# Moving two second-half patch-embedding units ahead of the first attention pieces, with matching reordering of image loads, stores, bias adds and group statistics on all engines

A Trainium2 kernel in raw Bass, reviewed for correctness before it was run.

## The reference

~~~python
import numpy as np
import jax
import jax.numpy as jnp
def _softmax(x, axis=-1):
    return jax.nn.softmax(x, axis=axis)
def _gelu(x):
    return jax.nn.gelu(x, approximate=True)
def _silu(x):
    return jax.nn.silu(x)
def _sigmoid(x):
    return jax.nn.sigmoid(x)
def _layernorm(x, axis=-1, eps=1e-05):
    m = jnp.mean(x, axis=axis, keepdims=True)
    v = jnp.var(x, axis=axis, keepdims=True)
    return (x - m) / jnp.sqrt(v + eps)
def _scatter_add(tgt, idx, src, axis=0):
    return tgt.at[idx].add(src)
def _segment_sum(src, seg, n):
    return jax.ops.segment_sum(src, seg, n)
kernel_name = 'mk_early_fusion_d1_tok_img1024_r4_399f87'
def setup_inputs(seed: int=0):
    np.random.seed(seed)
    _w = jnp.asarray
    def _rec_inputs():
        import jax
        import jax.numpy as jnp
        _rk = jax.random.key(seed)
        x = -0.00016672 + 0.999947 * jax.random.normal(jax.random.fold_in(_rk, 1), (64, 3, 64, 64), jnp.float32)
        txt = -0.000497171 + 0.57724 * jax.random.normal(jax.random.fold_in(_rk, 2), (64, 77, 256), jnp.float32)
        return (x, txt)
    x, txt = _rec_inputs()
    def _L0_tok_setup():
        import jax, jax.numpy as jnp
        import numpy as np
        IMG = 96
        PATCH = 16
        CH = 3
        EMBED = 256
        PATCH_DIM = CH * PATCH * PATCH
        def _patchify(x):
            B, C, H, Wd = x.shape
            hp, wp = (H // PATCH, Wd // PATCH)
            p = x.reshape(B, C, hp, PATCH, wp, PATCH)
            p = p.transpose(0, 2, 4, 1, 3, 5)
            return p.reshape(B, hp * wp, C * PATCH * PATCH)
        key = jax.random.key(seed)
        kx, kw, kb, kc = jax.random.split(key, 4)
        x = jax.random.normal(kx, (64, CH, IMG, IMG), dtype=jnp.float32)
        bound = 1.0 / np.sqrt(PATCH_DIM)
        W = jax.random.uniform(kw, (PATCH_DIM, EMBED), minval=-bound, maxval=bound, dtype=jnp.float32)
        b = jax.random.uniform(kb, (EMBED,), minval=-bound, maxval=bound, dtype=jnp.float32)
        cls_token = jnp.zeros((1, 1, EMBED), dtype=jnp.float32)
        return {'x': x, 'W': W, 'b': b, 'cls_token': cls_token}
    _L0_tok_all = _L0_tok_setup()
    _L0_tok_in = {k: v for k, v in _L0_tok_all.items() if k in ('W', 'b', 'cls_token')}
    del _L0_tok_all
    def _L0_attn_setup():
        import jax, jax.numpy as jnp
        import numpy as np
        NUM_HEADS = 16
        key = jax.random.key(seed)
        ks = jax.random.split(key, 6)
        B, S, D = (2, 512, 256)
        x = jax.random.normal(ks[0], (B, S, D), dtype=jnp.float32)
        scale = 1.0 / np.sqrt(D)
        Wq = jax.random.normal(ks[1], (D, D), dtype=jnp.float32) * scale
        Wk = jax.random.normal(ks[2], (D, D), dtype=jnp.float32) * scale
        Wv = jax.random.normal(ks[3], (D, D), dtype=jnp.float32) * scale
        Wo = jax.random.normal(ks[4], (D, D), dtype=jnp.float32) * scale
        bo = jax.random.normal(ks[5], (D,), dtype=jnp.float32) * 0.01
        return {'x': x, 'Wq': Wq, 'Wk': Wk, 'Wv': Wv, 'Wo': Wo, 'bo': bo}
    _L0_attn_all = _L0_attn_setup()
    _L0_attn_in = {k: v for k, v in _L0_attn_all.items() if k in ('Wq', 'Wk', 'Wv', 'Wo', 'bo')}
    del _L0_attn_all
    def _L0_ffn_setup():
        import jax, jax.numpy as jnp
        import numpy as np
        B, T, C, H, E = (4, 512, 256, 512, 8)
        CAPACITY_FACTOR = 1.0
        key = jax.random.key(seed)
        ks = jax.random.split(key, 5)
        scale = 0.02
        return {'x': jax.random.normal(ks[0], (B, T, C), dtype=jnp.float32), 'Wg': jax.random.normal(ks[1], (E, C), dtype=jnp.float32) * scale, 'W1': jax.random.normal(ks[2], (E, H, C), dtype=jnp.float32) * scale, 'W2': jax.random.normal(ks[3], (E, C, H), dtype=jnp.float32) * scale, 'W3': jax.random.normal(ks[4], (E, H, C), dtype=jnp.float32) * scale}
    _L0_ffn_all = _L0_ffn_setup()
    _L0_ffn_in = {k: v for k, v in _L0_ffn_all.items() if k in ('Wg', 'W1', 'W2', 'W3')}
    del _L0_ffn_all
    return {'x': x, 'txt': txt, 'L0_tok_W': _L0_tok_in['W'], 'L0_tok_b': _L0_tok_in['b'], 'L0_tok_cls_token': _L0_tok_in['cls_token'], 'L0_attn_Wq': _L0_attn_in['Wq'], 'L0_attn_Wk': _L0_attn_in['Wk'], 'L0_attn_Wv': _L0_attn_in['Wv'], 'L0_attn_Wo': _L0_attn_in['Wo'], 'L0_attn_bo': _L0_attn_in['bo'], 'L0_ffn_Wg': _L0_ffn_in['Wg'], 'L0_ffn_W1': _L0_ffn_in['W1'], 'L0_ffn_W2': _L0_ffn_in['W2'], 'L0_ffn_W3': _L0_ffn_in['W3']}
def reference(x, txt, L0_tok_W, L0_tok_b, L0_tok_cls_token, L0_attn_Wq, L0_attn_Wk, L0_attn_Wv, L0_attn_Wo, L0_attn_bo, L0_ffn_Wg, L0_ffn_W1, L0_ffn_W2, L0_ffn_W3):
    import jax
    import jax.numpy as jnp
    def _L0_tok_ref(x, W, b, cls_token):
        import jax, jax.numpy as jnp
        import numpy as np
        IMG = 96
        PATCH = 16
        CH = 3
        EMBED = 256
        PATCH_DIM = CH * PATCH * PATCH
        def _patchify(x):
            B, C, H, Wd = x.shape
            hp, wp = (H // PATCH, Wd // PATCH)
            p = x.reshape(B, C, hp, PATCH, wp, PATCH)
            p = p.transpose(0, 2, 4, 1, 3, 5)
            return p.reshape(B, hp * wp, C * PATCH * PATCH)
        B = x.shape[0]
        patches = _patchify(x)
        proj = jnp.einsum('bnd,de->bne', patches, W) + b
        cls = jnp.broadcast_to(cls_token, (B, 1, cls_token.shape[-1]))
        return jnp.concatenate((cls, proj), axis=1)
    def _L0_attn_ref(x, Wq, Wk, Wv, Wo, bo):
        import jax, jax.numpy as jnp
        import numpy as np
        NUM_HEADS = 16
        B, S, D = x.shape
        H = NUM_HEADS
        hd = D // H
        def split_heads(t):
            return t.reshape(B, S, H, hd).transpose(0, 2, 1, 3)
        q = split_heads(x @ Wq)
        k = split_heads(x @ Wk)
        v = split_heads(x @ Wv)
        scores = jnp.einsum('bhsd,bhtd->bhst', q, k)
        causal = jnp.triu(jnp.ones((S, S), dtype=bool), k=1)
        scores = jnp.where(causal, -jnp.inf, scores)
        attn = jax.nn.softmax(scores * hd ** (-0.5), axis=-1)
        out = jnp.einsum('bhst,bhtd->bhsd', attn, v)
        out = out.transpose(0, 2, 1, 3).reshape(B, S, D)
        return out @ Wo + bo
    def _L0_ffn_ref(x, Wg, W1, W2, W3):
        import jax, jax.numpy as jnp
        import numpy as np
        B, T, C, H, E = (4, 512, 256, 512, 8)
        CAPACITY_FACTOR = 1.0
        b, t, c = x.shape
        e = Wg.shape[0]
        n = b * t
        capacity = max(1, int(CAPACITY_FACTOR * n / e))
        x_flat = x.reshape(n, c)
        scores = (x_flat @ Wg.T).T
        top_vals, token_idx = jax.lax.top_k(scores, capacity)
        token_w = jax.nn.softmax(top_vals, axis=-1)
        xg = x_flat[token_idx]
        h = jax.nn.silu(jnp.einsum('eic,ehc->eih', xg, W1)) * jnp.einsum('eic,ehc->eih', xg, W3)
        y = jnp.einsum('eih,ech->eic', h, W2) * token_w[..., None]
        out = jnp.zeros_like(x_flat).at[token_idx.reshape(-1)].add(y.reshape(-1, c))
        return out.reshape(b, t, c)
    h = _L0_tok_ref(x, L0_tok_W, L0_tok_b, L0_tok_cls_token)
    h = jnp.concatenate([h, txt], axis=1)
    h = h + _L0_attn_ref(_layernorm(h, axis=-1), L0_attn_Wq, L0_attn_Wk, L0_attn_Wv, L0_attn_Wo, L0_attn_bo)
    h = h + _L0_ffn_ref(_layernorm(h, axis=-1), L0_ffn_Wg, L0_ffn_W1, L0_ffn_W2, L0_ffn_W3)
    return h
_drawn_inputs = setup_inputs
def setup_inputs(seed=0):
    import zlib
    import numpy as np
    out = dict(_drawn_inputs(seed))
    spreads = {'L0_tok_cls_token': (0.0, 0.1)}
    factors = {'L0_attn_bo': 3.542,
     'L0_ffn_Wg': 8.0,
     'L0_ffn_W1': 8.0,
     'L0_ffn_W2': 8.0,
     'L0_ffn_W3': 8.0}
    for name, (base, spread) in spreads.items():
        noise = np.random.default_rng([zlib.crc32(name.encode()), seed]).standard_normal(out[name].shape)
        drawn = base * np.exp(spread * noise) if base else spread * noise
        out[name] = jnp.asarray(drawn.astype(out[name].dtype))
    for name, factor in factors.items():
        out[name] = (out[name] * factor).astype(out[name].dtype)
    return out
~~~

## The kernel before

This version passed the check below.

Parts that the change does not touch are left out, as marked.

~~~python
import concourse.bass as bass
from concourse import mybir
from contextlib import ExitStack
F32 = mybir.dt.float32
BF16 = mybir.dt.bfloat16
F16 = mybir.dt.float16
I32 = mybir.dt.int32
U32 = mybir.dt.uint32
ALU = mybir.AluOpType
ACT = mybir.ActivationFunctionType
AX = mybir.AxisListType
ITEMS, CHANNELS, IMAGE = 64, 3, 64
PATCH = 16
GRID = IMAGE // PATCH
PATCHES = GRID * GRID
PATCH_DIM = CHANNELS * PATCH * PATCH
TEXT = 77
DIM = 256
ROWS = 1 + PATCHES + TEXT
HEADS, HEAD = 16, 16
EXPERTS, HIDDEN = 8, 512
TOKENS = ITEMS * ROWS
CAPACITY = TOKENS // EXPERTS
EPS = 1e-5
P = 128
CHUNKS = DIM // P
PER = 4
GROUPS = ITEMS // PER
SPAN = PER * ROWS
LOOP = 8
MASKED = -1e30
ROW = DIM + EXPERTS
CUTS_IN = 4
ROUNDS, UNROLLED = 16, 4
TILES = -(-CAPACITY // P)
LAST = CAPACITY - (TILES - 1) * P
HALVES = ((0, 3), (3, TILES))
HM = HIDDEN // P
SEGS = P // EXPERTS
CUTS = [(c * P, min(P, SPAN - c * P)) for c in range(-(-SPAN // P))]
OWN_TOP, ROUTED = 3, 3 + 2 + 3 * ROUNDS + 3 + 16
QK_SCALE, V_SCALE, P_SCALE = 32.0, 64.0, 4096.0
PAIRS = HEADS // 2
VCOLS = 2 * HEAD + 1
SIDE = HEADS - 1
TAG = 64
class Step:
    def __init__(self, b, turn=None, stride=LOOP):
        self.b, self.turn, self.stride = b, turn, stride
    def n(self, f):
        v = f(self.b)
        return v if self.turn is None else v + (f(self.b + self.stride) - v) * self.turn
FIRST_STEPS, LAST_STEP = 2 * LOOP, 4 * (GROUPS - 1) + 13
LOOP_TURNS = GROUPS // 2 - 3
# ... lines 55 to 65 left out
    with eng.Fori(0, EXPERTS // 2 - 2) as turn:
        for e in range(2, 4):
            step(Step(e, turn, stride=2))
    for e in range(EXPERTS - 2, EXPERTS):
        step(Step(e))
SPLIT = ("q", "k", "v")
def pieces(b):
    g, k = divmod(b, PER)
    kinds = ([("gateT", g - 3, 0), ("q", g + 1, 0), ("q", g + 1, 1)],
             [("k", g + 1, 0), ("k", g + 1, 1)],
             [("x2T", g - 2, 0), ("x2T", g - 2, 1), ("v", g + 1, 0)],
             [("v", g + 1, 1), ("gate", g - 2, 0), ("xT", g + 2, 0), ("xT", g + 2, 1)])[k]
    return [t for t in kinds if 0 <= t[1] < GROUPS]
def ring_tiles(b):
    probs = [("probsT", b - 2, r) for r in range(4)] if 0 <= b - 2 < ITEMS else []
    attn = [("attnT", b - 4, 0)] if 0 <= b - 4 < ITEMS else []
    return probs[0:2] + pieces(b) + attn + probs[2:4]
UNITS = 2 * GRID
FIRST_PIECES = [(_kind, _g, _i) for _kind, _g in (("xT", 0), ("q", 0), ("k", 0), ("v", 0), ("xT", 1))
                for _i in range(2)]
RING_AT = {}
SPLIT_AT = {}
def unit_tile(u, i):
    return 2 * u + i + (len(FIRST_PIECES) if u >= UNITS // 2 else 0)
_n, _m = UNITS, 0
for _t in FIRST_PIECES + [_t for _b in range(LAST_STEP) for _t in ring_tiles(_b)]:
    RING_AT[_t] = _n
    _n += 1
    if _t == FIRST_PIECES[-1]:
        _n += UNITS
    if _t[0] in SPLIT:
        SPLIT_AT[_t] = _m
        _m += 1
def build(nc, x, txt, tok_W, tok_b, cls_token, Wq, Wk, Wv, Wo, bo, Wg, W1, W2, W3, out):
    out_rows = out.rearrange("b s c -> (b s) c")
    patch_rows = nc.dram_tensor("patch_rows", [ITEMS, PATCHES, DIM], F32).ap()
    stored = nc.dram_tensor("stored", [TOKENS, ROW], F32).ap()
    gate_rows = nc.dram_tensor("gate_rows", [EXPERTS, TOKENS], F32).ap()
    q_rows = nc.dram_tensor("q_rows", [2, DIM, SPAN], F16).ap()
    k_rows = nc.dram_tensor("k_rows", [2, DIM, SPAN], F16).ap()
    ctx = ExitStack()
    with ctx:
        def sb(name, shape, dt=F32):
            return ctx.enter_context(nc.sbuf_tensor(name, shape, dt))
        def sem(name):
            return ctx.enter_context(nc.semaphore(name))
        ident = sb("ident", [P, P])
        ident_b = sb("ident_b", [P, P], BF16)
        iota_f = sb("iota_f", [P, P])
        ARENA = 48000
        arena = sb("arena", [P, ARENA])
        class Carve:
            def __init__(self):
                self.at = 0
            def __call__(self, *shape, dt=F32, parts=P):
                n = 1
                for s in shape:
                    n *= s
                words = n if dt in (F32, I32, U32) else (n + 1) // 2
                ap = arena[0:parts, self.at:self.at + words]
                self.at += (words + 7) // 8 * 8
                assert self.at <= ARENA, self.at
                if dt != F32:
                    ap = ap.bitcast(dt)[:, 0:n]
                if len(shape) > 1:
                    names = "abcde"[:len(shape)]
                    ap = ap.rearrange(f"p ({' '.join(names)}) -> p {' '.join(names)}",
                                      **dict(zip(names[1:], shape[1:])))
                return ap
        at = Carve()
        h = at(ITEMS, DIM, parts=ROWS)
# ... lines 137 to 193 left out
        recip_all = rt(EXPERTS)
        slotT = [rt(len(CUTS), EXPERTS, SEGS) for _ in range(2)]
        tag = [rt(len(CUTS), SEGS) for _ in range(2)]
        tag_i = rt(3, len(CUTS), SEGS, dt=I32)
        onehot = rt(len(CUTS), SEGS, P, dt=BF16)
        match = rt(len(CUTS), SEGS, TILES)
        tagged = rt(len(CUTS), SEGS, 2, TILES, dt=BF16)
        number = rt(2, TILES)
        index = [rt(TILES, dt=U32) for _ in range(2)]
# ... lines 203 to 212 left out
        S = ctx.enter_context(nc.psum_tensor("S", [P, 4, 512], F32))
        R = [ctx.enter_context(nc.psum_tensor(f"R{i}", [P, 512], F32)) for i in range(2)]
        B6 = ctx.enter_context(nc.psum_tensor("B6", [P, 512], F32))
        B7 = ctx.enter_context(nc.psum_tensor("B7", [P, 512], F32))
# ... lines 217 to 256 left out
        XG_TILES, W_TILES = TILES // 2, 6
        EXPERT_TILES = XG_TILES + W_TILES
        def ring_tile(kind, which, i=0):
            n = RING_AT[(kind, which, i)]
            return n % 2, n // 2 + 1
        def wait_moved(eng, kind, s, which, i=0):
            eng.wait_ge(s_free[ring_tile(kind, which(s.b), i)[0]],
                        s.n(lambda b: ring_tile(kind, which(b), i)[1]))
        def filled(kind, which, i=0):
            return RING_AT[(kind, which, i)] + 1
        def ering(e, i):
            return W_TILES + e * EXPERT_TILES + i
        def in_register(eng, n):
            counts = [k if isinstance(k, int) else eng.to_reg(k) for k in n]
            eng.wait_ge(s_const, 1)
            return counts
        def tile_rows(t):
            return P if t < TILES - 1 else LAST
        @block.sync
        def _(sp):
            xv = x.rearrange("b c (g i) w -> b g c (i w)", g=GRID)
            n = ITEMS // 8
            def load_images(t):
                for c in range(CHANNELS):
                    sp.dma_start(images[t][:, c, :], xv[32 * t:32 * (t + 1), :, c, :]).then_inc(s_images[t], 16)
            def load_text(q):
                sp.dma_start(h[1 + PATCHES:ROWS, n * q:n * (q + 1), :],
                             txt[n * q:n * (q + 1)].rearrange("b s c -> s b c")).then_inc(s_text[q // 4], 16)
            load_images(0)
            sp.dma_start(tokw, tok_W.rearrange("(k p) e -> p k e", p=P)).then_inc(s_patchw, 16)
            sp.dma_start(tokb, tok_b.rearrange("(a e) -> a e", a=1).to_broadcast([P, DIM])).then_inc(s_patchw, 16)
            sp.dma_start(h[0:1, :, :], cls_token.to_broadcast([1, ITEMS, DIM])).then_inc(s_text[0], 16)
            for q in range(1):
                load_text(q)
            for w, dram in ((wq, Wq), (wk, Wk), (wv, Wv), (wo, Wo)):
                sp.dma_start(w, dram.rearrange("(k p) e -> p k e", p=P)).then_inc(s_weights, 16)
            sp.dma_start(wg_rows, Wg).then_inc(s_weights, 16)
            sp.dma_start(bo_rep, bo.rearrange("(a e) -> a e", a=1).to_broadcast([ROWS, DIM])
                         ).then_inc(s_weights, 16)
            by_row = patch_rows.rearrange("b (i j) e -> (b i) j e", i=GRID)
            def store_patches(u):
                t, j = divmod(u, GRID)
                sp.wait_ge(s_patch_sb, u + 1)
                sp.dma_start(by_row[P * t:P * (t + 1), j, :], patch_sb[u % 2]).then_inc(s_patch_out[u % 2], 16)
            def reload_patches(t):
                for i in range(2):
                    sp.wait_ge(s_patch_out[i], 16 * (t + 1) * GRID // 2)
                half = slice(ITEMS // 2 * t, ITEMS // 2 * (t + 1))
                sp.dma_start(h[1:1 + PATCHES, half, :], patch_rows[half].rearrange("b n e -> n b e")
                             ).then_inc(s_rows_in[t], 16)
            for u in range(UNITS // 2):
                store_patches(u)
                if 1 + u < 4:
                    load_text(1 + u)
                if u == 2:
                    load_images(1)
            reload_patches(0)
            for q in range(4, 8):
                load_text(q)
            def restack(kind, s, which, gpar, first=False):
                parts, rows = (q_parts, q_rows) if kind == "q" else (k_parts, k_rows)
                s_out, s_in, reads = (s_q_out, s_q_in, 4) if kind == "q" else (s_k_out, s_k_in, 8)
                split, read, written, scored = in_register(sp, [
                    s.n(lambda b: SPLIT_AT[(kind, which(b), 1)] + 1), s.n(lambda b: 16 * reads * which(b)),
                    s.n(lambda b: 32 * (which(b) + 1)), s.n(lambda b: 4 * PER * (which(b) - 1))])
                sp.wait_ge(s_split, split)
                if which(s.b) > 0:
                    sp.wait_ge(s_in, read)
                for i in range(2):
                    sp.dma_start(rows[i].rearrange("(c p) t -> p c t", p=P), parts[i]).then_inc(s_out, 16)
                sp.wait_ge(s_const, 1)
                sp.wait_ge(s_out, written)
                if which(s.b) >= 2:
                    sp.wait_ge(s_scores, scored)
                for mine in range(2):
                    for other in range(2):
                        if kind == "q":
                            p0 = 64 * other + 32 * mine
                            sp.dma_start(Q2[gpar][p0:p0 + 32],
                                         rows[mine].rearrange("(a p) t -> p a t", p=32)).then_inc(s_in, 16)
                        else:
                            for o in range(2):
                                p0 = 64 * mine + 32 * other + 16 * o
                                sp.dma_start(K2[gpar][p0:p0 + 16, :, o, :],
                                             rows[mine].rearrange("(a o p) t -> o p a t", o=2, p=16)[o]
                                             ).then_inc(s_in, 16)
            sp.wait_ge(s_const, 1)
            for kind, which, i in FIRST_PIECES:
                if kind in ("q", "k") and i == 1:
                    restack(kind, Step(0), lambda b: which, which % 2)
            for u in range(UNITS // 2, UNITS):
                store_patches(u)
            reload_patches(1)
            def step(s):
                b = s.b
                g, k = divmod(b, PER)
                if k == 0 and g + 1 < GROUPS:
                    restack("q", s, lambda b: b // PER + 1, (g + 1) % 2)
                if k == 0 and 0 <= g - 2 < GROUPS:
                    rows = bass.ds(s.n(lambda b: b - 2 * PER), PER)
                    sp.wait_ge(s_res, s.n(lambda b: b - 4))
                    sp.dma_start(out.rearrange("b s c -> s b c")[:, rows, :], h[:, rows, :]).then_inc(s_h_out, 16)
                if k == 0 and 0 <= g - 3 < GROUPS:
                    par = (g - 3) % 2
                    wait_moved(sp, "gateT", s, lambda b: b // PER - 3)
                    sp.dma_start(stored.rearrange("(b s) c -> s b c", s=ROWS)[
                        :, bass.ds(s.n(lambda b: b - 3 * PER), PER), :], xn2[par]).then_inc(s_stored[par], 16)
                if k == 1 and g + 1 < GROUPS:
                    restack("k", s, lambda b: b // PER + 1, (g + 1) % 2)
                if k == 3 and 0 <= g - 2 < GROUPS:
                    par = g % 2
                    wait_moved(sp, "gate", s, lambda b: b // PER - 2)
                    sp.dma_start(gate_rows[:, bass.ds(s.n(lambda b: (b // PER - 2) * SPAN), SPAN)], gate_sb[par]
# ... lines 370 to 392 left out
        def _(pool):
# ... lines 394 to 417 left out
                rows = h[:, bass.ds(g * PER, PER), :]
                pool.tensor_tensor(rows, rows, bo_rep.unsqueeze(1).to_broadcast([ROWS, PER, DIM]), ALU.add
                                   ).then_inc(s_bias, 1)
            def piece(kind, s, which, gpar, i):
                if kind not in SPLIT:
                    return
                n = SPLIT_AT[(kind, which(s.b), i)]
                pool.wait_ge(s_parted, s.n(lambda b: SPLIT_AT[(kind, which(b), i)] + 1))
                if kind == "v":
                    items = v[gpar][:, 2 * i:2 * i + 2]
                    high, low = items[:, :, :, 0:HEAD], items[:, :, :, HEAD:2 * HEAD]
                    whole = staged[n % 2][0:ROWS].rearrange("p (i h d) -> p i h d", i=2, d=HEAD)
                else:
                    high, low = ((q_parts if kind == "q" else k_parts)[j][:, i, :] for j in range(2))
                    whole = staged[n % 2][:, 0:SPAN]
                pool.tensor_tensor(low, whole, high, ALU.subtract).then_inc(s_split, 1)
            def group_pieces(s):
                for kind, which, i in pieces(s.b):
                    piece(kind, s, lambda b, lag=which - s.b // PER: b // PER + lag, which % 2, i)
            pool.wait_ge(s_weights, 16 * 6)
            for g in range(2):
                power(0, g + 1)
                for kind, which, i in FIRST_PIECES:
                    if which == g:
                        piece(kind, Step(0), lambda b: which, which % 2, i)
                add_bias(g, g + 1)
            def step(s):
                b = s.b
                g, k = divmod(b, PER)
                if k == 1 and 0 <= g - 2 < GROUPS:
                    power(1, s.n(lambda b: b // PER - 1))
                if k == 2 and g + 2 < GROUPS:
                    power(0, s.n(lambda b: b // PER + 3))
                group_pieces(s)
                if 0 <= b - 3 < ITEMS:
                    pool.wait_ge(s_unnormed, s.n(lambda b: b - 2))
                    pool.tensor_tensor(summed, unnormed[:, :, 0:HEAD], unnormed[:, :, HEAD:2 * HEAD], ALU.add
                                       ).then_inc(s_summed, 1)
                    pool.wait_ge(s_summed, s.n(lambda b: b - 2))
                    pool.wait_ge(s_recip, s.n(lambda b: b - 2))
                    if b - 3 > 0:
                        pool.wait_ge(s_ring, s.n(lambda b: filled("attnT", b - 4)))
                    pool.tensor_tensor(attn.rearrange("p (h d) -> p h d", d=HEAD), summed,
                                       recip.unsqueeze(2).to_broadcast([ROWS, HEADS, HEAD]), ALU.mult
                                       ).then_inc(s_norm, 1)
# ... lines 463 to 473 left out
            for i in range(2):
                pool.memset(slotT[i], -1.0)
                pool.memset(xg[i][:, TILES - 1, :], 0.0)
            pool.iota(tag_i[:, 0], pattern=[[P, len(CUTS)], [SPAN, SEGS]], base=0, channel_multiplier=1
                      ).then_inc(s_build2, 1)
            pool.wait_ge(s_build2, 1)
# ... lines 480 to 520 left out
            gather(Step(0), 0)
            gather(Step(0), 1)
            scatter(Step(0))
            with pool.Fori(0, EXPERTS // 2 - 1) as turn:
                for e in range(1, 3):
                    expert(Step(e, turn, stride=2))
            expert(Step(EXPERTS - 1))
        @block.scalar
        def _(act):
            def move(dst, src, bank):
                act.activation(dst, src, ACT.Copy).then_inc(s_free[bank], 1)
            def split(kind, s, which, i, high, whole, src, scale):
                act.activation(whole, src, ACT.Copy, scale=scale).then_inc(s_free[ring_tile(kind, which(s.b), i)[0]], 1)
                wait_moved(act, kind, s, which, i)
                act.activation(high, whole, ACT.Copy).then_inc(s_parted, 1)
            def move_patches(u):
                if u >= 2:
                    act.wait_ge(s_patch, u - 1)
                act.wait_ge(s_ring, unit_tile(u, 0) + 1)
                move(patchT[u % 2][:, 0:4, :], R[0][:, :].rearrange("p (k n) -> p k n", k=4), 0)
                act.wait_ge(s_ring, unit_tile(u, 1) + 1)
                move(patchT[u % 2][:, 4:6, :], R[1][:, 0:2 * P].rearrange("p (k n) -> p k n", k=2), 1)
            for u in range(UNITS // 2):
                move_patches(u)
            act.wait_ge(s_const, 1)
            def piece(kind, s, which, gpar, i):
                bank = ring_tile(kind, which(s.b), i)[0]
                if kind in ("q", "k") and i == 0 and which(s.b) > 0:
                    act.wait_ge(s_q_out if kind == "q" else s_k_out, s.n(lambda b: 32 * which(b)))
                if kind == "v" and i == 0 and which(s.b) >= 2:
                    act.wait_ge(s_pv, s.n(lambda b: 4 * PER * (which(b) - 1)))
                if kind == "gate" and which(s.b) >= 2:
                    act.wait_ge(s_gate_out[gpar], s.n(lambda b: 16 * (which(b) // 2)))
                act.wait_ge(s_ring, s.n(lambda b: filled(kind, which(b), i)))
                if kind == "xT":
                    move(xT[:, i, :], R[bank][:, 0:SPAN], bank)
                if kind in SPLIT:
                    n = SPLIT_AT[(kind, which(s.b), i)]
                    if n >= 2:
                        act.wait_ge(s_split, s.n(lambda b: SPLIT_AT[(kind, which(b), i)] - 1))
                if kind in ("q", "k"):
                    split(kind, s, which, i, (q_parts if kind == "q" else k_parts)[0][:, i, :],
                          staged[n % 2][:, 0:SPAN], R[bank][:, 0:SPAN], QK_SCALE)
                if kind == "v":
                    split(kind, s, which, i, v[gpar][:, 2 * i:2 * i + 2, :, 0:HEAD],
# ... lines 566 to 568 left out
                    move(x2T[:, i, :], R[bank][:, 0:SPAN], bank)
                if kind == "gate":
                    move(gate_sb[gpar], R[bank][0:EXPERTS, 0:SPAN], bank)
                if kind == "gateT":
                    move(xn2[gpar][:, :, DIM:ROW],
                         R[bank][0:ROWS, 0:PER * EXPERTS].rearrange("p (i e) -> p i e", i=PER), bank)
            def norm_row(norm, g, dst, count, i):
                if i == 0:
                    act.wait_ge(s_rstd[norm], count)
                ins = act.activation(dst[:, i, 0:DIM], h[:, g * PER + i, :], ACT.Identity,
                                     bias=shift[norm][:, i:i + 1], scale=rstd[norm][:, i:i + 1])
                if i == PER - 1:
                    ins.then_inc(s_normed[norm], 1)
            act.wait_ge(s_text[0], 16 * 5)
            act.wait_ge(s_rows_in[0], 16)
            for kind, which, i in FIRST_PIECES:
                if kind == "xT" and i == 0:
                    if which > 0:
                        act.wait_ge(s_ring, filled("xT", 0, 1))
                    for j in range(PER):
                        norm_row(0, which, xn, which + 1, j)
                piece(kind, Step(0), lambda b: which, which % 2, i)
            for u in range(UNITS // 2, UNITS):
                move_patches(u)
            def group_pieces(s):
                for kind, which, i in pieces(s.b):
                    piece(kind, s, lambda b, lag=which - s.b // PER: b // PER + lag, which % 2, i)
            def step(s):
                b = s.b
                def turned(r):
                    if 0 <= b - 2 < ITEMS:
                        if b - 2 > 0:
                            act.wait_ge(s_pv, s.n(lambda b: 4 * (b - 3) + r + 1))
                        act.wait_ge(s_ring, s.n(lambda b: filled("probsT", b - 2, r)))
                        act.activation(probT[0][:, r], R[ring_tile("probsT", b - 2, r)[0]][0:ROWS, 0:SPAN]
                                       .rearrange("p (j t) -> p j t", j=4), ACT.Copy, scale=P_SCALE
                                       ).then_inc(s_high, 1)
                def row(i):
                    g, k = divmod(b, PER)
                    if k == 1 and 0 <= g - 2 < GROUPS:
                        if i == 0 and g - 2 >= 2:
                            act.wait_ge(s_stored[g % 2], s.n(lambda b: 16 * ((b // PER - 2) // 2)))
                        norm_row(1, s.n(lambda b: b // PER - 2), xn2[g % 2], s.n(lambda b: b // PER - 1), i)
                    if k == 2 and g + 2 < GROUPS:
                        if i == 0:
# ... lines 614 to 644 left out
            def weights(s, first):
                par = (s.b + 1) % 2
                for i in range(W_TILES):
                    act.wait_ge(s_ering, s.n(lambda e: ering(e, XG_TILES + i + 1)))
                    src = R[ering(s.b, XG_TILES + i) % 2]
                    if i < 4:
                        dst = (w1T if i < 2 else w3T)[par][:, i % 2, :]
                        emove(i, dst, src[:, :])
                    else:
                        emove(i, w2T[par][:, 2 * (i - 4):2 * (i - 4) + 2, :],
                              src[:, :].rearrange("p (m c) -> p m c", m=2))
# ... lines 656 to 683 left out
                                   scale=token_w[par][0:n, t:t + 1]).then_inc(s_y_sb, 1)
            run_experts(act, expert)
        @block.vector
        def _(dve):
            def gather_columns(t):
                dve.wait_ge(s_images[t], 16 * CHANNELS)
                for c in range(CHANNELS):
                    last = dve.tensor_copy(
                        columns[t][:, c].rearrange("p j (i w) -> p j i w", i=PATCH),
                        images[t][:, c, :].rearrange("p (i j w) -> p j i w", i=PATCH, j=GRID))
                last.then_inc(s_columns, 1)
            def add_patch_bias(u):
                dve.wait_ge(s_patch, u + 1)
                if u >= 2:
                    dve.wait_ge(s_patch_out[u % 2], 16 * (u // 2))
                dve.tensor_tensor(patch_sb[u % 2], (B6, B7)[u % 2][:, 0:DIM], tokb, ALU.add
                                  ).then_inc(s_patch_sb, 1)
            gather_columns(0)
            dve.wait_ge(s_patchw, 32)
            for u in range(UNITS // 2):
                add_patch_bias(u)
            gather_columns(1)
            def norm_stats(norm, g, count, later=True):
                for i in range(PER):
                    last = dve.bn_stats(stats[norm][:, i, :], h[:, g * PER + i, :])
                last.then_inc(s_stats[norm], 1)
                before, count = in_register(dve, [count - 1, count])
                dve.wait_ge(s_stats[norm], count)
                if later:
                    dve.wait_ge(s_normed[norm], before)
                for i in range(PER):
                    last = dve.bn_aggr(mean_var[norm][:, i, :], stats[norm][:, i, :])
                last.then_inc(s_aggr[norm], 1)
                dve.wait_ge(s_aggr[norm], count)
                dve.tensor_scalar(minus_mean[norm], mean_var[norm][:, :, 0], -1.0, None, ALU.mult)
                dve.tensor_scalar(spread[norm], mean_var[norm][:, :, 1], EPS, None, ALU.add
                                  ).then_inc(s_var[norm], 1)
            dve.wait_ge(s_text[0], 16 * 5)
            dve.wait_ge(s_rows_in[0], 16)
            dve.wait_ge(s_const, 1)
            for g in range(2):
                norm_stats(0, g, g + 1, later=g > 0)
            for u in range(UNITS // 2, UNITS):
                add_patch_bias(u)
            dve.wait_ge(s_wgT, 1)
            dve.tensor_copy(wgT, B6[:, 0:CHUNKS * EXPERTS].rearrange("p (c e) -> p c e", c=CHUNKS)
                            ).then_inc(s_wgT_sb, 1)
            def step(s):
                b = s.b
                def scores(r):
                    return S[0:ROWS, r, 0:SPAN].rearrange("p (j t) -> p j t", j=4)
                def largest(r):
                    if b < ITEMS:
                        dve.wait_ge(s_scores, s.n(lambda b: 4 * b + r + 1))
                        dve.tensor_reduce(top[:, r, :], scores(r), AX.X, ALU.max).then_inc(s_max, 1)
                def turned(r):
                    if 0 <= b - 2 < ITEMS:
                        bank = ring_tile("probsT", b - 2, r)[0]
                        dve.wait_ge(s_high, s.n(lambda b: 4 * (b - 2) + r + 1))
                        dve.scalar_tensor_tensor(probT[1][:, r], R[bank][0:ROWS, 0:SPAN]
                                                 .rearrange("p (j t) -> p j t", j=4), P_SCALE, probT[0][:, r],
                                                 ALU.mult, ALU.subtract).then_inc(s_free[bank], 1)
                def less_largest(r):
                    if b < ITEMS:
                        dve.wait_ge(s_max, s.n(lambda b: 4 * b + r + 1))
# ... lines 749 to 753 left out
                if b == 2:
                    for i in range(2):
                        dve.wait_ge(s_patch_out[i], 16 * UNITS // 2)
                if b == 8:
                    dve.wait_ge(s_text[1], 16 * 4)
# ... lines 759 to 866 left out
            for i in range(2):
                dve.wait_ge(s_slotT, len(CUTS) * (i + 1))
                for c, (t0, n) in enumerate(CUTS):
                    last = dve.tensor_copy(slotT[i][0:n, c].rearrange("p e s -> p (e s)"),
                                           S[0:n, i, c * P:(c + 1) * P])
            then(last)
            def one_hots(s, ahead):
# ... lines 874 to 877 left out
                row_of = slotT[1][:, :, bass.ds(at_e, 1), :].rearrange("p c a s -> p c (a s)")
                shape = [P, len(CUTS), SEGS]
                dve.tensor_tensor(match, tile_of.unsqueeze(3).to_broadcast(shape + [TILES]),
                                  iota_f[:, 0:TILES].unsqueeze(1).unsqueeze(1).to_broadcast(shape + [TILES]),
# ... lines 882 to 919 left out
        def _(pe):
            def ring_free(kind, s, which, i):
                pe.wait_ge(s_free[ring_tile(kind, which(s.b), i)[0]],
                           s.n(lambda b: ring_tile(kind, which(b), i)[1] - 1))
            def turn_patches(u):
                t, j = divmod(u, GRID)
                if u % GRID == 0:
# ... lines 927 to 930 left out
                    for k in range(4 * i, min(4 * i + 4, PATCH_DIM // P)):
                        c, half = divmod(k, 2)
                        last = pe.transpose(R[i][:, P * (k % 4):P * (k % 4 + 1)],
                                            columns[t][:, c, j, P * half:P * (half + 1)], ident[:, :])
                    last.then_inc(s_ring, 1)
            def project_patches(u):
                for i in range(2):
                    pe.wait_ge(s_free[i], unit_tile(u, i) // 2 + 1)
                if u >= 2:
                    pe.wait_ge(s_patch_sb, u - 1)
                for k in range(PATCH_DIM // P):
                    last = pe.matmul((B6, B7)[u % 2][:, 0:DIM], patchT[u % 2][:, k, :], tokw[:, k, :],
                                     start=(k == 0), stop=(k == PATCH_DIM // P - 1))
                last.then_inc(s_patch, 1)
            pe.wait_ge(s_const, 1)
            turn_patches(0)
            pe.wait_ge(s_patchw, 32)
            def patches(units):
                for u in units:
                    if u + 1 in units:
                        turn_patches(u + 1)
                    project_patches(u)
            patches(range(UNITS // 2))
            pe.wait_ge(s_weights, 16 * 6)
            def also_moved(kind, s, which, next_bank):
                for i in range(2 if kind != "gate" else 1):
                    if ring_tile(kind, which(s.b), i)[0] != next_bank:
                        wait_moved(pe, kind, s, which, i)
            def piece(kind, s, which, gpar, i):
                bank = ring_tile(kind, which(s.b), i)[0]
                dst = R[bank]
                if kind in ("xT", "x2T"):
                    norm, rows = (0, xn) if kind == "xT" else (1, xn2[gpar])
                    pe.wait_ge(s_normed[norm], s.n(lambda b: which(b) + 1))
                    ring_free(kind, s, which, i)
                    for j in range(PER):
                        last = pe.transpose(dst[:, ROWS * j:ROWS * (j + 1)], rows[:, j, P * i:P * (i + 1)],
                                            ident[0:ROWS, 0:ROWS])
                if kind in ("q", "k"):
                    w = wq if kind == "q" else wk
                    also_moved("xT", s, which, bank)
                    ring_free(kind, s, which, i)
                    for k in range(CHUNKS):
                        last = pe.matmul(dst[:, 0:SPAN], w[:, k, P * i:P * (i + 1)], xT[:, k, :],
                                         start=(k == 0), stop=(k == CHUNKS - 1))
# ... lines 976 to 979 left out
                            last = pe.matmul(dst[0:ROWS, DIM * j:DIM * (j + 1)],
                                             xT[:, k, ROWS * (2 * i + j):ROWS * (2 * i + j + 1)], wv[:, k, :],
                                             start=(k == 0), stop=(k == CHUNKS - 1))
                if kind == "gate":
                    also_moved("x2T", s, which, bank)
                    ring_free(kind, s, which, i)
                    for k in range(CHUNKS):
                        last = pe.matmul(dst[0:EXPERTS, 0:SPAN], wgT[:, k, :], x2T[:, k, :],
                                         start=(k == 0), stop=(k == CHUNKS - 1))
                if kind == "gateT":
                    router, free = in_register(pe, [s.n(lambda b: ring_tile("gate", which(b))[1]),
                                                    s.n(lambda b: ring_tile("gateT", which(b))[1] - 1)])
                    if ring_tile("gate", which(s.b))[0] != bank:
                        pe.wait_ge(s_free[1 - bank], router)
                    pe.wait_ge(s_free[bank], free)
                    for j in range(PER):
                        last = pe.transpose(dst[0:ROWS, EXPERTS * j:EXPERTS * (j + 1)],
                                            gate_sb[gpar][:, ROWS * j:ROWS * (j + 1)],
                                            ident[0:EXPERTS, 0:EXPERTS])
                last.then_inc(s_ring, 1)
            for kind, which, i in FIRST_PIECES:
                piece(kind, Step(0), lambda b: which, which % 2, i)
            turn_patches(UNITS // 2)
            patches(range(UNITS // 2, UNITS))
            pe.wait_ge(s_patch_sb, UNITS)
            for c in range(CHUNKS):
                last = pe.transpose(B6[:, c * EXPERTS:(c + 1) * EXPERTS], wg_rows[:, c * P:(c + 1) * P],
                                    ident[0:EXPERTS, 0:EXPERTS])
            last.then_inc(s_wgT, 1)
            pe.wait_ge(s_wgT_sb, 1)
            def group_pieces(s):
                for kind, which, i in pieces(s.b):
                    piece(kind, s, lambda b, lag=which - s.b // PER: b // PER + lag, which % 2, i)
            def step(s):
                b = s.b
                def scores(ahead, r):
                    b = s.b + ahead
                    if b >= ITEMS:
                        return
                    gpar, item = b // PER % 2, b % PER
                    if item == 0 and r == 0:
                        pe.wait_ge(s_q_in, s.n(lambda b: 16 * 4 * ((b + ahead) // PER + 1)))
                        pe.wait_ge(s_k_in, s.n(lambda b: 16 * 8 * ((b + ahead) // PER + 1)))
                    if b > 0:
                        pe.wait_ge(s_sub, s.n(lambda b: 4 * (b + ahead) - 3 + r))
                    pe.matmul(S[0:ROWS, r, 0:SPAN], ident_b[0:ROWS, 0:ROWS],
# ... lines 1026 to 1032 left out
                def turn(r):
                    if not 0 <= b - 2 < ITEMS:
                        return
                    if r == 0:
                        pe.wait_ge(s_exp, s.n(lambda b: b - 1))
# ... lines 1038 to 1043 left out
                def outputs(behind, r):
                    b = s.b - behind
                    if not 0 <= b < ITEMS:
                        return
                    wait_moved(pe, "probsT", s, lambda b: b - behind, r)
                    gpar, item = b // PER % 2, b % PER
# ... lines 1050 to 1055 left out
                    for j in range(4):
                        head = 4 * r + j
                        dst = B7[0:ROWS, 0:VCOLS] if head == SIDE else \
                            B6[0:ROWS, VCOLS * head:VCOLS * (head + 1)]
                        for part in range(2):
# ... lines 1061 to 1098 left out
            def ering_tile(s, i):
                if s.b >= 0 or i - XG_TILES >= 2:
                    pe.wait_ge(s_emoved, s.n(lambda e: ering(e, i - 1)))
                return R[ering(s.b, i) % 2]
            def weights(s, tiles=range(W_TILES)):
                par = (s.b + 1) % 2
                if tiles[0] == 0:
                    pe.wait_ge(s_raw[par], s.n(lambda e: 48 * ((e + 1) // 2 + 1)))
                for i in tiles:
                    dst = ering_tile(s, XG_TILES + i)
                    for m in range(4):
                        if i < 4:
                            src = (w1_raw if i < 2 else w3_raw)[par][:, m, P * (i % 2):P * (i % 2 + 1)]
                        else:
                            hm = 2 * (i - 4) + m // 2
                            src = w2_raw[par][:, m % 2, P * hm:P * (hm + 1)]
# ... lines 1115 to 1140 left out
            def list_tokens(s, ahead):
                pe.wait_ge(s_onehot, s.n(lambda e: e + ahead + 1))
                if s.b + ahead > 0:
                    pe.wait_ge(s_number, s.n(lambda e: e + ahead))
                for c in range(len(CUTS)):
                    for g in range(SEGS):
                        last = pe.matmul(B7[:, DIM:DIM + 2 * TILES], onehot[:, c, g, :],
                                         tagged[:, c, g].rearrange("p a t -> p (a t)"),
                                         start=(c == 0 and g == 0), stop=(c == len(CUTS) - 1 and g == SEGS - 1))
                last.then_inc(s_list, 1)
            pe.wait_ge(s_dve, ROUTED)
            list_tokens(Step(0), 0)
            def expert(s):
# ... lines 1154 to 1181 left out
                for t in range(TILES):
                    n = tile_rows(t)
                    if t in (HALVES[0][0], HALVES[1][0]):
                        pe.wait_ge(s_hT, s.n(lambda e: 2 * HM * e + HM * (1 if t == 0 else 2)))
                    if t >= 2:
                        pe.wait_ge(s_y_sb, s.n(lambda e: TILES * e + t - 1))
# ... lines 1188 to 1192 left out
_INS = ['x', 'txt', 'L0_tok_W', 'L0_tok_b', 'L0_tok_cls_token', 'L0_attn_Wq', 'L0_attn_Wk', 'L0_attn_Wv',
        'L0_attn_Wo', 'L0_attn_bo', 'L0_ffn_Wg', 'L0_ffn_W1', 'L0_ffn_W2', 'L0_ffn_W3']
_OUTS = [((ITEMS, ROWS, DIM), 'float32')]
def kernel(**inputs):
# ... lines 1197 to 1202 left out
    for name in _INS:
        a = _np.ascontiguousarray(inputs[name])
        arrays[f"in_{name}_dram"] = a
        args.append(nc.dram_tensor(f"in_{name}_dram", a.shape, _mybir.dt.from_np(a.dtype), kind="ExternalInput").ap())
    for i, (shape, dtype) in enumerate(_OUTS):
        dt = _mybir.dt.from_np(_np.dtype(dtype))
        args.append(nc.dram_tensor(f"out_{i}_dram", shape, dt, kind="ExternalOutput").ap())
    build(nc, *args)
    r = _run(nc, [arrays], core_ids=[0])
    return r.results[0]["out_0_dram"]
~~~

## The change

The start-up phase embeds the image patches in eight units, four per half of the items. The first four used to run before the first attention group's pieces and the other four after them. The change introduces `EARLY_UNITS = 6`, so units 4 and 5 also run ahead of those pieces and fill time when TensorE would wait for the first half's rows to return. The second half's images are loaded earlier, ring tile numbers are shifted to match, and the vector, pool and sync streams are reordered so that the extra bias adds and stores fit around the first group's statistics.

~~~diff
--- before.py
+++ after.py
@@ -84,16 +84,17 @@
 FIRST_PIECES = [(_kind, _g, _i) for _kind, _g in (("xT", 0), ("q", 0), ("k", 0), ("v", 0), ("xT", 1))
                 for _i in range(2)]
 RING_AT = {}
 SPLIT_AT = {}
+EARLY_UNITS = 6
 def unit_tile(u, i):
-    return 2 * u + i + (len(FIRST_PIECES) if u >= UNITS // 2 else 0)
-_n, _m = UNITS, 0
+    return 2 * u + i + (len(FIRST_PIECES) if u >= EARLY_UNITS else 0)
+_n, _m = 2 * EARLY_UNITS, 0
 for _t in FIRST_PIECES + [_t for _b in range(LAST_STEP) for _t in ring_tiles(_b)]:
     RING_AT[_t] = _n
     _n += 1
     if _t == FIRST_PIECES[-1]:
-        _n += UNITS
+        _n += 2 * (UNITS - EARLY_UNITS)
     if _t[0] in SPLIT:
         SPLIT_AT[_t] = _m
         _m += 1
 def build(nc, x, txt, tok_W, tok_b, cls_token, Wq, Wk, Wv, Wo, bo, Wg, W1, W2, W3, out):
@@ -285,10 +286,10 @@
             load_images(0)
             sp.dma_start(tokw, tok_W.rearrange("(k p) e -> p k e", p=P)).then_inc(s_patchw, 16)
             sp.dma_start(tokb, tok_b.rearrange("(a e) -> a e", a=1).to_broadcast([P, DIM])).then_inc(s_patchw, 16)
             sp.dma_start(h[0:1, :, :], cls_token.to_broadcast([1, ITEMS, DIM])).then_inc(s_text[0], 16)
-            for q in range(1):
-                load_text(q)
+            load_images(1)
+            load_text(0)
             for w, dram in ((wq, Wq), (wk, Wk), (wv, Wv), (wo, Wo)):
                 sp.dma_start(w, dram.rearrange("(k p) e -> p k e", p=P)).then_inc(s_weights, 16)
             sp.dma_start(wg_rows, Wg).then_inc(s_weights, 16)
             sp.dma_start(bo_rep, bo.rearrange("(a e) -> a e", a=1).to_broadcast([ROWS, DIM])
@@ -307,11 +308,11 @@
             for u in range(UNITS // 2):
                 store_patches(u)
                 if 1 + u < 4:
                     load_text(1 + u)
-                if u == 2:
-                    load_images(1)
             reload_patches(0)
+            for u in range(UNITS // 2, EARLY_UNITS):
+                store_patches(u)
             for q in range(4, 8):
                 load_text(q)
             def restack(kind, s, which, gpar, first=False):
                 parts, rows = (q_parts, q_rows) if kind == "q" else (k_parts, k_rows)
@@ -343,9 +344,9 @@
             sp.wait_ge(s_const, 1)
             for kind, which, i in FIRST_PIECES:
                 if kind in ("q", "k") and i == 1:
                     restack(kind, Step(0), lambda b: which, which % 2)
-            for u in range(UNITS // 2, UNITS):
+            for u in range(EARLY_UNITS, UNITS):
                 store_patches(u)
             reload_patches(1)
             def step(s):
                 b = s.b
@@ -436,8 +437,9 @@
                     piece(kind, s, lambda b, lag=which - s.b // PER: b // PER + lag, which % 2, i)
             pool.wait_ge(s_weights, 16 * 6)
             for g in range(2):
                 power(0, g + 1)
+            for g in range(2):
                 for kind, which, i in FIRST_PIECES:
                     if which == g:
                         piece(kind, Step(0), lambda b: which, which % 2, i)
                 add_bias(g, g + 1)
@@ -539,9 +541,9 @@
                 act.wait_ge(s_ring, unit_tile(u, 0) + 1)
                 move(patchT[u % 2][:, 0:4, :], R[0][:, :].rearrange("p (k n) -> p k n", k=4), 0)
                 act.wait_ge(s_ring, unit_tile(u, 1) + 1)
                 move(patchT[u % 2][:, 4:6, :], R[1][:, 0:2 * P].rearrange("p (k n) -> p k n", k=2), 1)
-            for u in range(UNITS // 2):
+            for u in range(EARLY_UNITS):
                 move_patches(u)
             act.wait_ge(s_const, 1)
             def piece(kind, s, which, gpar, i):
                 bank = ring_tile(kind, which(s.b), i)[0]
@@ -587,9 +589,9 @@
                         act.wait_ge(s_ring, filled("xT", 0, 1))
                     for j in range(PER):
                         norm_row(0, which, xn, which + 1, j)
                 piece(kind, Step(0), lambda b: which, which % 2, i)
-            for u in range(UNITS // 2, UNITS):
+            for u in range(EARLY_UNITS, UNITS):
                 move_patches(u)
             def group_pieces(s):
                 for kind, which, i in pieces(s.b):
                     piece(kind, s, lambda b, lag=which - s.b // PER: b // PER + lag, which % 2, i)
@@ -702,8 +704,9 @@
             dve.wait_ge(s_patchw, 32)
             for u in range(UNITS // 2):
                 add_patch_bias(u)
             gather_columns(1)
+            add_patch_bias(UNITS // 2)
             def norm_stats(norm, g, count, later=True):
                 for i in range(PER):
                     last = dve.bn_stats(stats[norm][:, i, :], h[:, g * PER + i, :])
                 last.then_inc(s_stats[norm], 1)
@@ -722,9 +725,12 @@
             dve.wait_ge(s_rows_in[0], 16)
             dve.wait_ge(s_const, 1)
             for g in range(2):
                 norm_stats(0, g, g + 1, later=g > 0)
-            for u in range(UNITS // 2, UNITS):
+                if g == 0:
+                    for u in range(UNITS // 2 + 1, EARLY_UNITS):
+                        add_patch_bias(u)
+            for u in range(EARLY_UNITS, UNITS):
                 add_patch_bias(u)
             dve.wait_ge(s_wgT, 1)
             dve.tensor_copy(wgT, B6[:, 0:CHUNKS * EXPERTS].rearrange("p (c e) -> p c e", c=CHUNKS)
                             ).then_inc(s_wgT_sb, 1)
@@ -949,9 +955,9 @@
                 for u in units:
                     if u + 1 in units:
                         turn_patches(u + 1)
                     project_patches(u)
-            patches(range(UNITS // 2))
+            patches(range(EARLY_UNITS))
             pe.wait_ge(s_weights, 16 * 6)
             def also_moved(kind, s, which, next_bank):
                 for i in range(2 if kind != "gate" else 1):
                     if ring_tile(kind, which(s.b), i)[0] != next_bank:
@@ -998,10 +1004,10 @@
                                             ident[0:EXPERTS, 0:EXPERTS])
                 last.then_inc(s_ring, 1)
             for kind, which, i in FIRST_PIECES:
                 piece(kind, Step(0), lambda b: which, which % 2, i)
-            turn_patches(UNITS // 2)
-            patches(range(UNITS // 2, UNITS))
+            turn_patches(EARLY_UNITS)
+            patches(range(EARLY_UNITS, UNITS))
             pe.wait_ge(s_patch_sb, UNITS)
             for c in range(CHUNKS):
                 last = pe.transpose(B6[:, c * EXPERTS:(c + 1) * EXPERTS], wg_rows[:, c * P:(c + 1) * P],
                                     ident[0:EXPERTS, 0:EXPERTS])
~~~

## The check

The check is the build for the chip, then a run in the instruction-level simulator with its race detector on. The run must end, and the outputs must be finite and agree with the reference within bounds. The ways it can end:

A. it passes
B. a data race: two accesses to the same memory (SBUF, PSUM or DRAM) that nothing orders, a PSUM bank conflict among them
C. a semaphore race: a wait that different increments can meet, or an increment or clear that is not ordered with a wait and can change what the wait sees
D. deadlock or hang: instructions wait on each other for ever, whether the build finds the cycle, the simulator stops, or the run times out
E. NaN or inf turns up in an output or on the way
F. wrong values: finite, but they differ from the reference by more than the check allows
G. a read of memory that was never written or still holds another tile's data, or an access out of bounds
H. the build refuses the kernel: no space, an operand or instruction that the hardware rules do not allow, or a check of the builder such as low-precision accumulation
I. the chip stops the program with an error

## The review, before the run

**Ring numbering.** `UNITS` is 8 and `FIRST_PIECES` has 10 entries.
- Units 0 to 5 take tiles 0 to 11, the first pieces take 12 to 21, and units 6 and 7 take 22 to 25.
- The steps start at 26, as before. Every offset is even, so `n % 2` still gives the same bank.
- ACT moves tiles in the same order: six units, the pieces, two units. `s_ring` and `s_free` counts agree.

**patch_sb and patch_rows.**
- `add_patch_bias(4)` waits for `s_patch_out[0]` at 32, and unit 5 waits for `s_patch_out[1]` at 32. Units 0 to 3 supply both.
- `reload_patches(0)` waits for 32 on each, and the stores of units 4 and 5 come after it on SP. `reload_patches(1)` waits for 64. Safe.

**B6 and B7.** `project_patches(u)` waits for `s_patch_sb` at `u - 1`, so the bias add of unit u-2 has read the bank. Safe.

**Pool order.** `power(0, 2)` now precedes the group 0 splits. By its count it needs group 1's statistics.
- Those wait for `s_normed[0]` at 1, which ACT raises after group 0's norm rows, before any split wait.
- No cycle shows here, although the body of `power` is not shown.

**images[1].** `load_images(1)` now runs at the start, where it used to follow `store_patches(2)`. The carving is not shown. If `images[1]` shared bytes with `images[0]` or `columns[0]`, this would race. The separate list entries and `s_images[t]` semaphores suggest that it does not.

**columns and the TensorE look-ahead.** This place deserves the least trust. `patches` turns one unit ahead:

`if u + 1 in units: turn_patches(u + 1)`, followed by `project_patches(u)`.

With `range(UNITS // 2)`, unit 4 was not in the range, so `project_patches(3)` ran with no turn before it. With `range(EARLY_UNITS)` the PE order becomes turn 3, project 2, **turn 4, project 3**, turn 5, project 4, project 5.

Unit 4 is the first unit of the second half. `turn_patches(4)` has t = 1, j = 0 and reads `columns[1]`. The body of `if u % GRID == 0:` is not shown. It must be the wait on `s_columns` for `t + 1`, here 2, because this is where a new half's columns are first read and `gather_columns` increments `s_columns` once per half.

The second increment comes from DVE, whose order is:

`for u in range(UNITS // 2): add_patch_bias(u)`, then `gather_columns(1)`, then `add_patch_bias(UNITS // 2)`.

`add_patch_bias(3)` begins with `dve.wait_ge(s_patch, u + 1)`, which is 4. Only `project_patches` raises `s_patch`, once per unit. The values are:
- PE has finished project 0, 1 and 2, so `s_patch` = 3. It stands in turn 4 waiting for `s_columns` ≥ 2.
- DVE has finished bias adds 0, 1 and 2 and waits for `s_patch` ≥ 4. `gather_columns(1)` is behind that wait, so `s_columns` = 1.
- The fourth `s_patch` increment is in `project_patches(3)`, behind the PE wait.

PE waits for DVE and DVE waits for PE. The Trainium skill's "TensorE: Matmul & The Clock Gate" says matmuls keep program order and only weight loads are pulled ahead, so project 3 cannot overtake turn 4. VectorE is strictly first-in, first-out.

The other engines pile up behind. ACT's `move_patches(4)` wants `s_ring` ≥ 9 while it stands at 8. SP's `store_patches(3)` wants `s_patch_sb` ≥ 4 while it stands at 3.

The early `load_images(1)` does not help, because the data is in SBUF but the gather is never reached. The cycle would open if `gather_columns(1)` came before `add_patch_bias(3)`, or if the look-ahead stopped at the half boundary.

If the hidden line held no wait, turn 4 would read `columns[1]` before `gather_columns(1)` fills it.

**Numerics, shapes, dtypes.** No operand changes, so nothing new arises.

A 3%, B 3%, C 1%, D 90%, E 0.5%, F 0.5%, G 1%, H 0.5%, I 0.5%.

Forecast: D.

## The result

The version deadlocked.

~~~text
DeadlockException: Deadlock detected!
simulate(): machine quiescent with 19 timeline(s) still parked — deadlock:
  core 0 I-1245: parked on SemWait { wait: SyncWait { sync_type: semaphore, id: 117, ant_name: Some("s_ring"), wait_mode: sem_ge_imm, wait_value: Some(9), wait_reg: None }, receive_overhead_ns: 8 }
  core 0 I-1247: parked on DeviceAcquire { device: Engine { engine: Activation, component: WAIT_STAGE }, role: OTHER, parts: DeviceParts { mask: 65535, mode: 0 } }
  core 0 I-1249: parked on DeviceAcquire { device: Engine { engine: Activation, component: WAIT_STAGE }, role: OTHER, parts: DeviceParts { mask: 65535, mode: 0 } }
  core 0 I-3286: parked on SemWait { wait: SyncWait { sync_type: semaphore, id: 111, ant_name: Some("s_patch"), wait_mode: sem_ge_imm, wait_value: Some(4), wait_reg: None }, receive_overhead_ns: 11 }
  core 0 I-529: parked on SemWait { wait: SyncWait { sync_type: semaphore, id: 142, ant_name: Some("s_var0"), wait_mode: sem_ge_imm, wait_value: Some(1), wait_reg: None }, receive_overhead_ns: 35 }
  core 0 I-531: parked on DeviceAcquire { device: Engine { engine: Pool, component: WAIT_STAGE }, role: OTHER, parts: DeviceParts { mask: 65535, mode: 0 } }
  core 0 I-533: parked on DeviceAcquire { device: Engine { engine: Pool, component: WAIT_STAGE }, role: OTHER, parts: DeviceParts { mask: 65535, mode: 0 } }
  core 0 I-535: parked on DeviceAcquire { device: Engine { engine: Pool, component: WAIT_STAGE }, role: OTHER, parts: DeviceParts { mask: 65535, mode: 0 } }
  core 0 I-537: parked on DeviceAcquire { device: Engine { engine: Pool, component: WAIT_STAGE }, role: OTHER, parts: DeviceParts { mask: 65535, mode: 0 } }
  core 0 I-539: parked on DeviceAcquire { device: Engine { engine: Pool, component: WAIT_STAGE }, role: OTHER, parts: DeviceParts { mask: 65535, mode: 0 } }
  core 0 I-541: parked on DeviceAcquire { device: Engine { engine: Pool, component: WAIT_STAGE }, role: OTHER, parts: DeviceParts { mask: 65535, mode: 0 } }
  core 0 I-543: parked on DeviceAcquire { device: Engine { engine: Pool, component: WAIT_STAGE }, role: OTHER, parts: DeviceParts { mask: 65535, mode: 0 } }
  core 0 I-545: parked on DeviceAcquire { device: Engine { engine: Pool, component: WAIT_STAGE }, role: OTHER, parts: DeviceParts { mask: 65535, mode: 0 } }
  core 0 I-553: parked on DeviceAcquire { device: Engine { engine: Pool, component: ISSUE_QUEUE }, role: OTHER, parts: DeviceParts { mask: 65535, mode: 0 } }
  core 0 I-5558: parked on SemWait { wait: SyncWait { sync_type: semaphore, id
~~~

## The repair

A later version passed the same check. Against the failing version:

~~~diff
--- before.py
+++ after.py
@@ -696,22 +696,22 @@
                 last.then_inc(s_columns, 1)
             def add_patch_bias(u):
                 dve.wait_ge(s_patch, u + 1)
                 if u >= 2:
                     dve.wait_ge(s_patch_out[u % 2], 16 * (u // 2))
                 dve.tensor_tensor(patch_sb[u % 2], (B6, B7)[u % 2][:, 0:DIM], tokb, ALU.add
                                   ).then_inc(s_patch_sb, 1)
             gather_columns(0)
             dve.wait_ge(s_patchw, 32)
-            for u in range(UNITS // 2):
+            for u in range(UNITS // 2 + 1):
+                if u == 2:
+                    gather_columns(1)
                 add_patch_bias(u)
-            gather_columns(1)
-            add_patch_bias(UNITS // 2)
             def norm_stats(norm, g, count, later=True):
                 for i in range(PER):
                     last = dve.bn_stats(stats[norm][:, i, :], h[:, g * PER + i, :])
                 last.then_inc(s_stats[norm], 1)
                 before, count = in_register(dve, [count - 1, count])
                 dve.wait_ge(s_stats[norm], count)
                 if later:
                     dve.wait_ge(s_normed[norm], before)
                 for i in range(PER):
~~~

## Why

**The fault.** The change passes `patches(range(EARLY_UNITS))` on TensorE, but leaves `gather_columns(1)` on VectorE behind the bias adds of units 0 to 3. `patches` turns one unit ahead: `if u + 1 in units:` calls `turn_patches(u + 1)` before `project_patches(u)`. With `EARLY_UNITS = 6`, unit 4 is in the range, so the turn of unit 4 comes before the projection of unit 3.

TensorE, in code order: turn 0, turn 1, project 0, turn 2, project 1, turn 3, project 2, **turn 4**, project 3. Turn 4 has `t = 1` and transposes `columns[t]`, which `gather_columns(1)` fills.

VectorE, in code order: `gather_columns(0)`, bias adds 0, 1, 2, **3**, then `gather_columns(1)`. Bias add 3 first runs `dve.wait_ge(s_patch, u + 1)`, which asks for 4.

TensorE stands at turn 4, and its fourth `s_patch` increment is in project 3, after that point. VectorE stands at bias add 3, and the gather that TensorE needs comes after that point. Each holds what the other waits for.

**The tool's numbers.** Each turn raises `s_ring` twice, so turns 0 to 3 give 8. ACT in `move_patches(4)` passes `act.wait_ge(s_patch, u - 1)` at 3. It then waits for `unit_tile(4, 0) + 1 = 9`, which is the printed `wait_value: Some(9)`. A second printed wait, `s_patch` at `Some(4)`, matches bias add 3, because projects 0 to 2 leave `s_patch` at 3. The wait on `s_var0` at 1 is a consequence: that semaphore is raised in `norm_stats`, which VectorE runs later. The instructions parked on `WAIT_STAGE` and `ISSUE_QUEUE` are queued behind these waits.

In the version before the change, `range(UNITS // 2)` ended at unit 3. Project 3 had no turn in front of it, and turn 4 came only after the first pieces.

**The repair.** The old code issued bias adds 0 to 3, the gather, then bias add 4. The repaired loop, `for u in range(UNITS // 2 + 1)` with `if u == 2: gather_columns(1)`, issues adds 0 and 1, the gather, then adds 2, 3 and 4. The order of the bias adds is unchanged. The separate `add_patch_bias(UNITS // 2)` is only folded into the loop. The one change in order is that the gather moves ahead of adds 2 and 3.

This cures the cycle. The gather now stands behind add 1, which needs `s_patch` at 2, and project 1 precedes turn 4 on TensorE. Project 3 itself asks for the `s_free` counts of its own two tiles, which ACT supplies in `move_patches(3)`, and for `s_patch_sb` at 2, which adds 0 and 1 supply.

The repair leans on one line of the change under review, the early `load_images(1)`. In its old place it followed `store_patches(2)`, which waits for `s_patch_sb` at 3 and so for add 2. A gather ahead of add 2 would then have waited on a load behind add 2 (by count, not run). Placing the gather just ahead of add 3 would also break the cycle (by count, not run).

The repair touches neither the Pool reordering, the bias adds inside the `norm_stats` loop, the SP stores nor the ring numbers. The passing run has them all as changed, so they are not the cause.

**Not settled.** The tool text is cut off inside the wait of I-5558, before its semaphore is named, and no wait that can be read in it is TensorE's. The body of `if u % GRID == 0:` is also left out. That it waits for the second `s_columns` increment is an inference. It rests on the data dependence and on the repair, which moves only the gather that raises it.

## On a chip

The fault would hang the chip too: the waits form a cycle in each engine's own program order, so no timing can satisfy them, and the run would end in a timeout. This rests on the counts in the code (with TensorE's wait on `s_columns` inferred) and on the Trainium skill's "Debugging Trainium Hangs", which names unsatisfiable semaphore waits as a cause of kernel hangs; no chip run is shown.

## The review in hindsight

The review named the cause and chose the right letter. The deciding step was to write out the look-ahead order across the half boundary, "turn 3, project 2, **turn 4, project 3**", and set it beside VectorE's order, in which `gather_columns(1)` follows the bias add of unit 3. It then put values on both sides: `s_patch` at 3 against 4, and `s_ring` at 8 against 9. The tool printed both of those waits.

It filled the left-out body of `if u % GRID == 0:` from what was printed: `gather_columns` raises `s_columns` once per half, and that line marks the first read of a half. It also named the alternative, a read of `columns[1]` before `gather_columns(1)` fills it, if no wait stood there. Its remedy, the gather ahead of `add_patch_bias(3)`, is close to the repair, which puts the gather one unit earlier.

Its values for SP (`s_patch_sb`) and for TensorE's own wait cannot be checked against the cut tool text. No real flaw appears.

## What to carry to other kernels

When the range of a loop with look-ahead is widened, write out the new order at the old end of the range, because an iteration that used to have nothing ahead of it now has a prefetch in front of its own work. For each new prefetch, find the producer on the other engine and check that nothing before that producer waits for work behind the prefetch. When a producer is moved earlier, check the same for its own input, as here the image load had to be issued before the earlier gather could run.
